# A change to a kernel

A Trainium2 kernel in raw Bass. Each change is traced through the code before it is run; then its result is given, and at the end why.

## The inputs

From the reference program:

~~~python
kernel_name = 'mk_adaln_d1_jaxref_r4_555c22'
~~~

The reference program's inputs, by name, type and shape:

~~~text
L0_attn_x: float32 [4, 512, 512]
L0_attn_Wq: float32 [512, 2048]
L0_attn_bq: float32 [2048]
L0_attn_Wk: float32 [512, 2048]
L0_attn_bk: float32 [2048]
L0_attn_Wv: float32 [512, 2048]
L0_attn_bv: float32 [2048]
L0_attn_Wo: float32 [2048, 512]
L0_attn_bo: float32 [512]
L0_ffn_gate_weight: float32 [8, 512]
L0_ffn_w_gate: float32 [8, 352, 512]
L0_ffn_w_up: float32 [8, 352, 512]
L0_ffn_w_down: float32 [8, 512, 352]
L0_ffn_sw_gate: float32 [704, 512]
L0_ffn_sw_up: float32 [704, 512]
L0_ffn_sw_down: float32 [512, 704]
L0_c: float32 [4, 512]
L0_wmod: float32 [512, 3072]
~~~

## The kernel

This version passes the check below. Parts that the changes do not touch are left out, as marked.

~~~python
from contextlib import ExitStack
import numpy as np
import concourse.bass as bass
from concourse import mybir
F32 = mybir.dt.float32
F32R = mybir.dt.float32r
I32 = mybir.dt.int32
U32 = mybir.dt.uint32
ALU = mybir.AluOpType
ACT = mybir.ActivationFunctionType
AX_X = mybir.AxisListType.X
P = 128
D = 512
DC = D // P
B = 4
T = 512
TT = T // P
NT = B * TT
N = B * T
H = 16
HP = H // 2
HD = H * P
NIT = HP * B
TRI = TT * (TT + 1) // 2 * P
E = 8
F = 352
FC = 3
FK = [P, P, F - 2 * P]
NX = E + 2
WG, WU, WD = 0, DC * F, 2 * DC * F
WE = 2 * DC * F + FC * D
NCH = 4 * NIT
CH = NX * WE // NCH
NSLOT = 2 * NT + E - 1
NB1 = 6
NB2 = NT - NB1
R0 = NT + NB1
Z0 = R0 + NSLOT
NJ = Z0 + NB2
NOH = 40
WGA = F + E
WUA = DC * WGA
# ... lines 43 to 48 left out
EPS = 1e-5
assert CH * NCH == NX * WE and NSLOT % 2 == 1 and R0 % 2 == 0 and NB1 % 2 == 0 and F == sum(FK)
# ... lines 51 to 57 stand in the diff
PT_AT = [0, T, 2 * T]
PT_BANKS = [4, 5, 0]
# ... lines 60 to 78 left out
def half_banks(v):
    return [6, 7, 0, 1, 2, 3, 6] if v == 0 else [BANK_SEQ[(7 * (v - 1) + k) % 8] for k in range(7)]
# ... lines 81 to 86 stand in the diff
    half(0)
    plain(2)
    plain(3)
    for v in range(1, NV):
        half(v)
# ... lines 92 to 111 left out
def adaln_layer(nc, x, wq, bq, wk, bk, wv, bv, wo, bo, gate_t, wexp, c_t, wmod, ident_in, causal_in,
                tri_in, coef_in, out):
    ctx = ExitStack()
    with ctx:
# ... lines 116 to 125 left out
        wx_hi_d = dram("experts_hi", (P, NX * WE))
        wx_lo_d = dram("experts_lo", (P, NX * WE))
        rows_d = dram("ffn_rows", (N, D))
        y_d = dram("slot_results", (NSLOT * P, D))
        bank = [ctx.enter_context(nc.psum_tensor(f"bank{i}", [P, T], F32)) for i in range(8)]
# ... lines 131 to 153 left out
        raw = [chunks(k * DC * 2 * P, "c n", c=DC, n=2 * P) for k in range(2)]
# ... lines 155 to 186 left out
        def t_part(j, k, which):
            if j == 1:
                return (h_hi, h_lo)[which][:, (2 * k + 1) * DC:(2 * k + 1) * DC + 2, :]
            at = 6 * which + {3: 0, 4: 2, 2: 4}[j]
# ... lines 191 to 198 left out
        wv_raw = sbuf(s2, "wv_raw", [P, DC, 2 * P])
        q_raw = sbuf(s2, "q_raw", [P, H, 64])
        wv_hi = sbuf(s2, "wv_hi", [P, DC, 2 * P], F32R)
        wv_lo = sbuf(s2, "wv_lo", [P, DC, 2 * P], F32R)
# ... lines 203 to 206 left out
        wo_raw = sbuf(s2, "wo_raw", [P, 2, D])
# ... lines 208 to 219 left out
        wo_hi = sbuf(s2, "wo_hi", [P, 2, D], F32R)
        wo_lo = sbuf(s2, "wo_lo", [P, 2, D], F32R)
        ch_raw = sbuf(s2, "ch_raw", [P, 2, CH])
        ch_hi = sbuf(s2, "ch_hi", [P, 2, CH], F32R)
        ch_lo = sbuf(s2, "ch_lo", [P, 2, CH], F32R)
# ... lines 225 to 233 left out
        h2 = sbuf(s3, "h2", [P, TT, D])
        xin = sbuf(s3, "xin", [P, 2, D])
# ... lines 236 to 238 left out
        g_raw = sbuf(s3, "g_raw", [P, DC, E])
# ... lines 240 to 274 left out
        g_hi, g_lo = (w[:, 0:WUA].rearrange("p (c n) -> p c n", c=DC)[:, :, F:WGA] for w in (w_hi, w_lo))
# ... lines 276 to 278 left out
        const_ld = sem("const_ld")
# ... lines 280 to 322 left out
        wv_ld = sem("wv_ld")
        wo_ld = sem("wo_ld")
        k_ld = [sem("k_ld_even"), sem("k_ld_odd")]
        wv_ok = sem("wv_ok")
        wv_hi_ok = sem("wv_hi_ok")
        wo_ok = sem("wo_ok")
        acc_ok = sem("acc_ok")
        q_ld = sem("q_ld")
        q_ok = sem("q_split")
        v_full = sem("v_full")
        v_hi_ok = sem("v_hi_ok")
        v_ok = sem("v_ok")
        s_full = sem("s_full")
# ... lines 336 to 338 left out
        s_exp = sem("s_exp")
# ... lines 340 to 343 left out
        pt_ok = sem("pt_ok")
# ... lines 345 to 348 left out
        wo_add = sem("wo_add")
        ch_ld = [sem("ch_ld0"), sem("ch_ld1")]
        ch_ok = sem("ch_ok")
        ch_st = [sem("ch_st0"), sem("ch_st1")]
        bo_ld = sem("bo_ld")
        mods_ld = [sem(f"mods_ld{b}") for b in range(B)]
        we_ld = [sem(f"shared_ld{k}") for k in range(3)]
# ... lines 356 to 363 left out
        g_hi_ok = sem("g_hi_ok")
        h2_ok = sem("h2_ok")
        h2_st = sem("h2_st")
        g_ok = sem("g_ok")
# ... lines 368 to 370 left out
        xin_ld = [sem("xin_ld0"), sem("xin_ld1")]
        xg_ld = [sem("x_gathered0"), sem("x_gathered1")]
        xt_full = sem("xt_full")
# ... lines 374 to 407 left out
        def wait_apart(eng, *waits):
            waits = [(s, v if isinstance(v, int) else eng.to_reg(v)) for s, v in waits]
            eng.wait_ge(c_ld, 16)
            for s, v in waits:
                eng.wait_ge(s, v)
# ... lines 413 to 416 left out
        def walk_steps(eng, step):
            step(0, 0, True, False)
            with eng.Fori(0, HP - 1) as p:
                for b in range(1, B):
                    step(p, b, False, False)
                step(p + 1, 0, False, False)
            for b in range(1, B):
                step(HP - 1, b, False, b == B - 1)
# ... lines 425 to 431 left out
        rows_t = rows_d.rearrange("(t p) d -> p t d", p=P)
# ... lines 433 to 444 left out
        def _(sp):
# ... lines 446 to 492 left out
            def half(v):
# ... lines 494 to 513 left out
                else:
                    kv = K_NO[v]
                    for k, (done, count, b, h) in enumerate(((k22_ok, kv + 1, b1, 1), (kl_ok, 3 * kv + 1, b0, 0),
                                                             (kl_ok, 3 * kv + 2, b1, 0), (kl_ok, 3 * kv + 3, b0, 1))):
                        e = (4 * kv + k) % 3
                        sp.wait_ge(done, count)
# ... lines 520 to 522 left out
                if v == NV - 3:
                    sp.wait_ge(w_full, 7 * (NV - 2))
                    sp.dma_start(wv_raw[:, :, :], wv_v[:, :, 0:2 * P]).then_inc(wv_ld, 16)
# ... lines 526 to 535 left out
            def load_q(p, b):
                sp.dma_start(q_raw[:, :, :], q_v[:, b, :, bass.ds(p * 64, 64)]).then_inc(q_ld, 16)
            def load_k(n, s):
                sp.dma_start(k_both[s][:, :, :, :].bitcast(F32).rearrange("p k h t -> p (k h t)").unsqueeze(1),
                             k_v[:, bass.ds(n, 1), :]).then_inc(k_ld[s], 16)
# ... lines 541 to 545 left out
            sp.dma_start(wo_raw[:, :, :], wo_v[:, 0:2, :]).then_inc(wo_ld, 16)
            for s in range(2):
                sp.dma_start(ch_raw[:, s, :], wexp[:, s * CH:(s + 1) * CH]).then_inc(ch_ld[s], 16)
            def load_mods(b):
                sp.wait_ge(v_full, (NIT - B + b) * 2 + 2)
                sp.dma_start(mods[:, b, :, :].rearrange("p k d -> p (k d)"),
                             mod_d[b:b + 1, 2 * D:6 * D].to_broadcast([P, 4 * D])).then_inc(mods_ld[b], 16)
            def load_xr(b):
# ... lines 554 to 562 stand in the diff
                    if k == 0:
                        sp.dma_start(w[:, 0:WUA].bitcast(F32).rearrange("p (c n) -> p c n", c=DC)[:, :, 0:F],
                                     wx_d[:, src].rearrange("p (c n) -> p c n", c=DC)).then_inc(we_ld[k], 16)
                    else:
                        to = slice(at + DC * E, end + DC * E)
                        sp.dma_start(w[:, to].bitcast(F32), wx_d[:, src]).then_inc(we_ld[k], 16)
            def step(p, b, first, last):
                n = p * B + b
                tail = b - 1 if isinstance(p, int) and p == HP - 1 else -1
                if tail == 2:
                    sp.wait_ge(wv_ok, HP)
                    sp.wait_ge(q_ok, NIT * 2)
# ... lines 575 to 617 stand in the diff
            walk_steps(sp, step)
            load_mods(3)
            load_xr(3)
            def load_w(e, s):
                sp.dma_start(w_hi[:, s * W1:s * W1 + WE].bitcast(F32), wx_hi_d[:, e * WE:(e + 1) * WE]).then_inc(w_ld[s], 16)
# ... lines 623 to 630 stand in the diff
            sp.wait_ge(y_full, NT)
            load_w(0, 0)
            sp.wait_ge(tab_ok, 1)
            def routed(r, k):
                n = r + R0
                nxt = sp.value_load(tab[0:1, 3, bass.ds(r, 1)], min_val=1, max_val=E + 1)
# ... lines 637 to 646 left out
            def store_y(r, s):
                sp.wait_ge(y_ev, r + 1)
                sp.dma_start(y_t[:, bass.ds(r, 1), :], y_sb[:, s, :].unsqueeze(1)).then_inc(y_st[s], 16)
# ... lines 650 to 661 left out
        def _(pool):
# ... lines 663 to 667 left out
            def sums(i):
# ... lines 669 to 673 left out
                pool.tensor_tensor(s_raw[:, 2], w11, w21, ALU.subtract).then_inc(sum_ok, 1)
                pool.wait_ge(sum_ok, k + 1)
                pool.tensor_tensor(s_raw[:, 1], s_raw[:, 0], w11, ALU.subtract).then_inc(sum_ok, 1)
                pool.wait_ge(sum_ok, k + 3)
                pool.tensor_tensor(s_raw[:, 3], w12, s_raw[:, 1], ALU.subtract).then_inc(sum_ok, 1)
# ... lines 679 to 686 left out
            q_nat_hi = q_hi[:, :, :].rearrange("p h (r j) -> p h r j", j=H)
            q_nat_lo = q_lo[:, :, :].rearrange("p h (r j) -> p h r j", j=H)
            q_in = q_raw[:, :, :].rearrange("p j (h r) -> p h r j", h=2)
            def run(what, base):
                for k, (raw, hi, lo, waits, done) in enumerate(what):
                    wait_apart(pool, *waits)
                    pool.tensor_copy(hi, raw).then_inc(split_hi, 1)
                    pool.wait_ge(split_hi, base + (k + 1))
                    pool.tensor_tensor(lo, raw, hi.bitcast(F32), ALU.subtract).then_inc(done, 1)
            def half(v):
                if v in SUMS:
                    sums(SUMS[v])
                if v in K_NO:
                    if v == NV - 1:
                        pool.wait_ge(w_full, 7 * NV)
                        run([(q_in[:, 0], q_nat_hi[:, 0], q_nat_lo[:, 0], [(q_ld, 16)], q_ok),
                             (q_in[:, 1], q_nat_hi[:, 1], q_nat_lo[:, 1], [], q_ok)], 0)
                    for k, src in ((1, e1_s), (2, ct[0]), (3, ct[1])):
                        n = 4 * K_NO[v] + k
                        e = n % 3
# ... lines 707 to 716 stand in the diff
                pool.wait_ge(k_st[e], 16 * len([k for k in range(4 * NK) if k % 3 == e]))
            def c_pre(b):
                def scaled(t):
                    a = acc[:, b * TT + t, :]
                    pool.wait_ge(wo_add, (NIT - B + b) * TT + t + 1)
                    pool.tensor_tensor(a, a, mods[:, b, 0, :], ALU.mult).then_inc(x1_scaled, 1)
                pool.wait_ge(mods_ld[b], 16)
                scaled(0)
                for t in range(TT):
                    if t + 1 < TT:
                        scaled(t + 1)
                    a = acc[:, b * TT + t, :]
                    pool.wait_ge(x1_scaled, b * TT + t + 1)
                    pool.wait_ge(xr_ld, b * 16 + 16)
                    ins = pool.tensor_tensor(a, a, xr[:, t, :], ALU.add)
                ins.then_inc(x1_ok, 1)
            def c_seed_of(b):
                pool.wait_ge(c_var, b + 1)
                pool.tensor_tensor(rs0[:, :], ve[:, :], mh[:, :], ALU.pow).then_inc(c_seed, 1)
                pool.wait_ge(c_seed, b * C_SEED + 1)
                pool.tensor_tensor(nt1[:, :], rs0[:, :], rs0[:, :], ALU.mult).then_inc(c_seed, 1)
                pool.wait_ge(c_seed, b * C_SEED + 2)
                pool.tensor_tensor(nt2[:, :], nt1[:, :], ve[:, :], ALU.mult).then_inc(c_seed, 1)
                pool.wait_ge(c_seed, b * C_SEED + 3)
                pool.tensor_scalar(nt1[:, :], nt2[:, :], -0.5, 1.5, ALU.mult, ALU.add).then_inc(c_seed, 1)
                pool.wait_ge(c_seed, b * C_SEED + 4)
# ... lines 743 to 785 stand in the diff
            def add_y(t, n, s):
                wait_apart(pool, (y_gb, n + 1))
                pool.tensor_tensor(acc[:, bass.ds(t, 1), :], acc[:, bass.ds(t, 1), :], y_sb[:, s, :].unsqueeze(1),
                                   ALU.add).then_inc(y_add, 1)
            def quad0(b, hidden, first):
# ... lines 791 to 804 left out
            add_shared(NT - 1)
            add_shared(NT)
# ... lines 807 to 813 stand in the diff
                pool.indirect_dma_start(
                    out=xin[:, n % 2, :], out_offset=None, in_=rows_d,
                    in_offset=bass.IndirectOffsetOnAxis(ap=ids[:, r:r + 1], axis=0),
                    bounds_check=N - 1, oob_is_err=True).then_inc(xg_ld[n % 2], 16)
            gather_x(0)
            for n in range(NT + 3, R0 - 2):
# ... lines 820 to 848 left out
        def _(act):
# ... lines 850 to 885 left out
            def batch(b):
# ... lines 887 to 922 left out
            def half(v):
                i, s = HALVES[v]
                kind, pair = UNITS[i]
                if v:
                    act.wait_ge(half_ok, sum_count(v - 1, C11))
                    if v - 1 in K_NO:
                        act.wait_ge(kl_ok, 3 * K_NO[v - 1] + 1)
                else:
                    act.wait_ge(wq0_ok, 1)
                act.wait_ge(w_full, 7 * v + 1)
                act.activation(e1_s, bank[half_banks(v)[0]][:, :], ACT.Copy).then_inc(e1_ok, 1)
                if v in PREPARE:
                    unit_high(PREPARE[v])
                if v == 0:
                    batch(2)
                if v == NV - 3:
                    act.wait_ge(bo_ld, 16)
                    act.wait_ge(ul_ok, 2 * NU)
                    bias_rows(0)
                if v == NV - 2:
                    act.wait_ge(mod_full, 6)
                    bias_rows(3)
                if kind == "k":
                    for k, (done, src) in enumerate(((C22, g_s), (C11, e1_s), (C12, ct[0]), (C21, ct[1]))):
                        n = 4 * K_NO[v] + k
                        if n == 4 * NK - 1:
                            act.activation(ln_rs0[:, 0, 0:1], ident[:, 0:1], ACT.Exp)
                        if n >= 3:
                            act.wait_ge(k_st[n % 3], 16 * (n // 3))
                        elif n == 0:
                            act.wait_ge(t_ok, 8)
                        act.wait_ge(half_ok, sum_count(v, done))
                        act.activation(ring[n % 3][:, 0, :], src, ACT.Copy).then_inc(kh_ok, 1)
            stage1_order(plain, half)
            stage1_over(act)
            def step(p, b, first, last):
                n = p * B + b
                def exps(i, m):
# ... lines 961 to 964 left out
                    for r in rows:
                        at = ROW_AT[r] - ROW_AT[rows[0]]
# ... lines 967 to 970 left out
                    ins.then_inc(s_exp, 1)
# ... lines 972 to 978 left out
                def v_part(g):
                    if g == 0 and not first:
                        act.wait_ge(o_full, n * 2)
                    act.wait_ge(v_full, n * 2 + (g + 1))
# ... lines 983 to 990 left out
                def o_part(h):
                    free = [(wo_full, n * TT)] if h == 0 and not first else []
                    wait_apart(act, *free, (o_full, n * 2 + (h + 1)))
                    act.activation(o_hi[:, h, :], bank[6 + h][:, :], ACT.Identity,
                                   bias=bv_c[:, bass.ds(p * 2 + h, 1)]).then_inc(o_hi_ok, 1)
# ... lines 996 to 1015 left out
                if first:
# ... lines 1017 to 1019 left out
                else:
# ... lines 1021 to 1026 stand in the diff
                o_part(1)
                if not last:
                    exps(1, n + 1)
# ... lines 1030 to 1040 stand in the diff
                    act.activation(lg[:, bass.ds(n, 1), :], bank[0][:, F:WGA].unsqueeze(1), ACT.Copy).then_inc(lg_ok, 1)
                act.activation(gate_s[:, s, :], bank[0][:, 0:F], ACT.Silu).then_inc(silu_ok, 1)
                if prev:
                    ht_part(n - 1)
                if nxt:
                    if not (isinstance(n, int) and n == 0):
# ... lines 1047 to 1053 stand in the diff
                    y_part(n - 1, 1 - s)
            def ht_part(m):
# ... lines 1056 to 1059 left out
            def y_part(m, s):
                act.wait_ge(y_full, m + 1)
                if not (isinstance(m, int) and m < R0 + 2):
                    act.wait_ge(y_st[s], (m - (R0 + s)) * 8)
                act.activation(y_sb[:, s, :], bank[4 + s][:, :], ACT.Copy).then_inc(y_ev, 1)
            def weigh_first(i):
# ... lines 1066 to 1073 stand in the diff
                act.activation(sc[:, tiles, :], ra[:, tiles, :], ACT.Exp).then_inc(rt_exp, 1)
            def quad0(b, first):
                for i in range(TT):
                    n = b * TT + i
                    job(n, i % 2, None if first and i == 0 else "shared", True,
                        n + 3, b + 1 if i == 1 else None, True)
            quad0(0, True)
            with act.Fori(1, B - 1) as b:
                quad0(b, False)
            job(NT - 4, 0, "shared", True, NT - 1, None, True)
            scores(0)
            for n in range(NT - 3, NT):
                job(n, n % 2, "shared", True, n + 3 - NT, None, True)
            scores(1)
            for n in range(NT, R0):
                job(n, n % 2, "shared", True, n + 3 - NT if n + 3 < R0 else None)
            job(R0, 0, "shared", True)
            act.wait_ge(y_add, R0)
# ... lines 1092 to 1105 left out
        def _(pe):
            def mm3(dst, terms):
                k, last = 0, 3 * len(terms) - 1
# ... lines 1109 to 1133 left out
            pe.wait_ge(const_ld, 5 * 16)
# ... lines 1135 to 1160 left out
            def half(v):
                i, s = HALVES[v]
                k = (i + 1) % 2
                to = half_banks(v)
# ... lines 1165 to 1174 left out
                at = 2 * s * DC
# ... lines 1176 to 1181 left out
                def t_rows(j):
                    hi, lo = (t_part(j, s, which) for which in range(2))
# ... lines 1184 to 1220 left out
            def out_tile(m, pair, i, after):
                if i == 0:
                    pe.wait_ge(wo_ok, pair + 1)
                    pe.wait_ge(o_ok, m * 2 + 2)
                if after:
                    pe.wait_ge(*after)
                mm3(bank[out_banks(m)[i]][:, :],
                    [(o_hi[:, h, i * P:(i + 1) * P], o_lo[:, h, i * P:(i + 1) * P],
                      wo_hi[:, h, :], wo_lo[:, h, :]) for h in range(2)]).then_inc(wo_full, 1)
            def step(p, b, first, last):
                n = p * B + b
                def scores(i, m, s):
                    h, rows = i // 3, S_PARTS[i % 3]
                    if i % 3 == 0:
                        if i == 0:
                            to = b if m is n else b + 1
# ... lines 1237 to 1240 left out
                    for r in rows:
                        w = (r + 1) * P
                        at = ROW_AT[r] - ROW_AT[rows[0]]
# ... lines 1244 to 1248 left out
                def values(t):
# ... lines 1250 to 1260 left out
                    if i == 1:
                        ins.then_inc(v_full, 1)
                def turn(h):
                    pe.wait_ge(p_ok, n * 6 + (3 * h + 3))
                    for g, blocks in enumerate(PT_GROUPS):
                        if h or g < 2:
                            if not (first and h == 0):
                                pe.wait_ge(pt_ok, n * 6 + (3 * h + g - 2))
                        else:
                            pe.wait_ge(*((v_ok, 1) if first else (wo_add, n * TT)))
# ... lines 1271 to 1276 left out
                def weigh(h):
                    if not first:
                        pe.wait_ge(o_ok, n * 2 + (h - 1))
                    for g, blocks in enumerate(PT_GROUPS):
                        pe.wait_ge(pt_ok, n * 6 + (3 * h + g + 1))
                        pe.wait_ge(v_ok, n * 2 + (1 if g == 0 else 2))
# ... lines 1283 to 1313 left out
                if not first:
                    values(2)
                    values(3)
# ... lines 1317 to 1327 stand in the diff
                    pe.wait_ge(xt_ok, n)
# ... lines 1329 to 1334 stand in the diff
                if not (isinstance(n, int) and n == 0):
                    pe.wait_ge((silu_ok, mid_ok)[which], n)
                at = (WG, WUA if route else WU)[which]
                width = WGA if route and which == 0 else F
                mm3(bank[which][:, 0:width],
                    [(xt_hi[:, s, c, :], xt_lo[:, s, c, :], w_hi[:, wcol(wofs, at + c * width, width)],
                      w_lo[:, wcol(wofs, at + c * width, width)]) for c in range(DC)])\
                    .then_inc((gt_full, up_full)[which], 1)
# ... lines 1343 to 1354 left out
            def down(m, s, wofs, free, at=WD):
# ... lines 1356 to 1358 left out
                mm3(bank[4 + s][:, :],
                    [(ht_hi[0:FK[f], f, :], ht_lo[0:FK[f], f, :], w_hi[0:FK[f], wcol(wofs, at + f * D, D)],
                      w_lo[0:FK[f], wcol(wofs, at + f * D, D)]) for f in range(FC)]).then_inc(y_full, 1)
            def job(n, s, wofs, prev_ofs, route=False, prev=True, nxt=True, free=None, up_ld=None, prev_at=WD,
                    gathered=False):
                half(n, s, wofs, 0, route)
                if up_ld:
                    pe.wait_ge(*up_ld)
                if prev:
                    turn_mid(n - 1, 1 - s)
                half(n, s, wofs, 1, route)
                if nxt:
# ... lines 1371 to 1393 stand in the diff
            job(3, 1, 0, 0, route=True, free=(y_gb, 1), prev_at=WDA)
            with pe.Fori(2, NT // 2) as j:
                for k in range(2):
                    job(j * 2 + k, k, 0, 0, route=True, free=(y_gb, j * 2 + (k - 2)), prev_at=WDA)
# ... lines 1398 to 1423 left out
            def routed(j):
                for k in range(2):
# ... lines 1426 to 1429 left out
                    at = offset(r)
# ... lines 1431 to 1452 left out
        def _(dve):
# ... lines 1454 to 1503 left out
            def h_low(b, i):
                dve.wait_ge(hhi_ok, b * TT + (i + 1))
                to = (slice(None), slice(b * DC, (b + 1) * DC), slice(i * P, (i + 1) * P))
# ... lines 1507 to 1557 left out
            def half(v):
# ... lines 1559 to 1617 left out
                if v == NV - 2:
# ... lines 1619 to 1621 left out
                    dve.tensor_tensor(wv_lo[:, :, :], wv_raw[:, :, :], wv_hi[:, :, :].bitcast(F32), ALU.subtract)\
                       .then_inc(wv_ok, 1)
# ... lines 1624 to 1635 left out
            def low(dst, src, hi, bias, done):
                if bias is None:
                    dve.tensor_tensor(dst, src, hi.bitcast(F32), ALU.subtract).then_inc(done, 1)
                else:
                    dve.scalar_tensor_tensor(out=dst, in0=src, scalar=bias, in1=hi.bitcast(F32),
                                             op0=ALU.add, op1=ALU.subtract).then_inc(done, 1)
            def step(p, b, first, last):
                n = p * B + b
                def maxima(i, m):
                    h, rows = i // 3, S_PARTS[i % 3]
                    dve.wait_ge(s_full, m * 6 + (i + 1))
# ... lines 1647 to 1654 left out
                    for r in rows:
                        at = ROW_AT[r] - ROW_AT[rows[0]]
# ... lines 1657 to 1663 left out
                def invert(i, m):
                    h, rows = i // 3, S_PARTS[i % 3]
                    dve.wait_ge(s_exp, m * 6 + (i + 1))
# ... lines 1667 to 1672 left out
                def pt_part(h, g):
                    dve.wait_ge(pt_hi_ok, n * 6 + (3 * h + g + 1))
                    cols = slice(PT_AT[g], PT_AT[g] + PT_LEN[g])
                    low(pt_lo[:, h, cols], bank[PT_BANKS[g]][:, 0:PT_LEN[g]], pt_hi[:, h, cols], None, pt_ok)
                def o_part(h):
                    dve.wait_ge(o_hi_ok, n * 2 + (h + 1))
                    low(o_lo[:, h, :], bank[6 + h][:, :], o_hi[:, h, :], bv_c[:, bass.ds(p * 2 + h, 1)], o_ok)
                def add(i):
                    if not first:
# ... lines 1682 to 1688 stand in the diff
                    maxima(0, n)
                    maxima(1, n)
                    invert(0, n)
                if not first:
# ... lines 1693 to 1695 left out
                add(0)
                add(1)
# ... lines 1698 to 1730 stand in the diff
                if not last:
                    invert(0, n + 1)
# ... lines 1733 to 1739 stand in the diff
                dve.wait_ge(wo_full, m * TT + (i + 1))
                t = b * TT + i
                src = bank[out_banks(m)[i]]
                dve.tensor_tensor(acc[:, t, :], acc[:, t, :], src[:, :], ALU.add).then_inc(wo_add, 1)
            def c_stats(b, t):
                dve.wait_ge(x1_ok, b + 1)
                dve.bn_stats(stat[:, t, :], acc[:, b * TT + t, :]).then_inc(c_stat, 1)
            def c_moments(b):
                dve.wait_ge(c_stat, b * TT + TT)
                for t in range(TT):
                    ins = dve.bn_aggr(mv[:, t, :], stat[:, t, :])
                ins.then_inc(c_chain, 1)
                dve.wait_ge(c_chain, b + 1)
                dve.tensor_scalar(ve[:, :], mv[:, :, 1], EPS, None, ALU.add).then_inc(c_var, 1)
# ... lines 1754 to 1775 stand in the diff
                    ins = dve.tensor_tensor(ht_lo[0:FK[f], f, :], bank[3][0:FK[f], f * P:(f + 1) * P],
                                            ht_hi[0:FK[f], f, :].bitcast(F32), ALU.subtract)
                ins.then_inc(ht_ok, 1)
            def gb_row(b):
                return mods[:, bass.ds(b, 1), 3, :]
# ... lines 1781 to 1786 left out
            def job(n, s, prev, nxt, b_prev=None, after_xt=None):
                if prev:
                    ht_part(n - 1)
                dve.wait_ge(up_full, n + 1)
                dve.wait_ge(silu_ok, n + 1)
                if not (isinstance(n, int) and n < 2):
                    dve.wait_ge(ht_full, n - 1)
                dve.tensor_tensor(h_mid[:, s, :], gate_s[:, s, :], bank[1][:, 0:F], ALU.mult).then_inc(mid_ok, 1)
                if nxt:
                    xt_part(n + 1, 1 - s)
                if after_xt:
# ... lines 1798 to 1814 stand in the diff
                    if i == 1:
                        c_moments(b + 2)
                    if i == 2:
                        c_rstd(b + 2)
                        c_rows(b + 2, 0)
# ... lines 1820 to 1836 left out
            def less_max(tiles):
                dve.wait_ge(lg_ok, tiles.stop)
                link(dve.tensor_reduce(r1[:, 0, tiles], lg[:, tiles, :], AX_X, ALU.max))
                dve.tensor_tensor(ra[:, tiles, :], lg[:, tiles, :], bt(r1[:, 0, tiles], tiles),
                                  ALU.subtract).then_inc(rt_sub, 1)
# ... lines 1842 to 1868 left out
            count = bank[7][:, NT * E:2 * NT * E].rearrange("p (t e) -> p e t", e=E)
# ... lines 1870 to 1928 left out
            def table():
                count, odd, all_ = (j_f[:, k, 1:] for k in range(3))
# ... lines 1931 to 1939 left out
                dve.tensor_tensor(tab[:, 4, :], j_f[:, 4, 1:], tab[:, 5, :], ALU.subtract).then_inc(tab_ok, 1)
# ... lines 1941 to 1956 left out
            position(0)
            position(1)
# ... lines 1959 to 1965 stand in the diff
            tile_match(1)
# ... lines 1967 to 1987 left out
            def add_last(i):
                a = h2[:, i % TT, :]
                k = GATHER[i] - NB1
                dve.wait_ge(y_full, Z0 + k + 1)
                dve.tensor_tensor(a, a, bank[4 + (Z0 + k) % 2][:, :], ALU.add).then_inc(y_gb, 1)
                dve.wait_ge(y_gb, R0 + k + 1)
# ... lines 1994 to 2024 left out
        for at, w in ((WG, g), (WU, u)):
# ... lines 2026 to 2057 left out
~~~

## The check

Each version is built for the chip and then run in the instruction-level simulator with its race detector on. The run must end, and the outputs must be finite and agree with the reference within bounds. A version can fail by a data race, a semaphore race, a deadlock, NaN or inf, wrong values, a read of memory that it has not written, or a refusal by the build. The simulator fills memory that was never written with NaN and refuses most reads of bytes that still belong to an earlier tile.

## Change 1, to the kernel above

~~~diff
--- before.py
+++ after.py
@@ -51,7 +51,7 @@
 GATHER = [t for k in range(NB1) for t in (NB1 + k, k)] + list(range(2 * NB1, NT))
 TOKENS_AT = [NT + 2, NT + 3]
 def out_banks(m):
-    return [0, 1, 6, 7] if isinstance(m, int) and m == NIT - 1 else [1, 0, 1, 0]
+    return [6, 7, 4, 5] if isinstance(m, int) and m == NIT - 1 else [1, 0, 1, 0]
 ROUTES = [slice(0, NT - TT), slice(NT - TT, NT)]
 ROW_AT = [r * (r + 1) // 2 * P for r in range(TT)]
 PT_GROUPS = [[(0, 0)], [(1, 0), (3, (TT - 1) * P)], [(2, 0)]]
@@ -81,6 +81,12 @@
 G_SUM, W_SUM, U_SUM, C22, C11, C12, C21 = 1, 2, 3, 4, 5, 6, 7
 def sum_count(v, what):
     return 7 * v + what
+def chunks_of(p, b, first):
+    if first:
+        return 0, 2
+    if isinstance(p, int) and p == HP - 1 and b:
+        return 0, 0
+    return (-2, 2, 7, 12)[b], (4, 5, 5, 4)[b]
 def stage1_order(plain, half):
     plain(0)
     plain(1)
@@ -554,9 +560,9 @@
                 if b:
                     sp.wait_ge(x1_ok, b)
                 sp.dma_start(xr[:, :, :], x_t[:, b * TT:(b + 1) * TT, :]).then_inc(xr_ld, 16)
-            def store_h2(b):
-                sp.wait_ge(h2_ok, b * TT + TT)
-                sp.dma_start(rows_t[:, b * TT:(b + 1) * TT, :], h2[:, :, :]).then_inc(h2_st, 16)
+            def store_h2(b, lo=0, hi=TT):
+                sp.wait_ge(h2_ok, b * TT + hi)
+                sp.dma_start(rows_t[:, b * TT + lo:b * TT + hi, :], h2[:, lo:hi, :]).then_inc(h2_st, 16)
             def load_shared(k, at, end):
                 src = slice(E * WE + at, E * WE + end)
                 for w, wx_d in ((w_hi, wx_hi_d), (w_lo, wx_lo_d)):
@@ -575,43 +581,60 @@
                     sp.dma_start(g_raw[:, :, :], gate_t.rearrange("(c p) e -> p c e", p=P)).then_inc(const_ld, 16)
                     sp.dma_start(tri[:, :], tri_in).then_inc(const_ld, 16)
                     sp.dma_start(coef[:, :], coef_in).then_inc(const_ld, 16)
-                if not last:
-                    if not first:
-                        sp.wait_ge(s_full, n * 6)
-                        load_k(n + 1, (b + 1) % 2)
-                    sp.wait_ge(q_ok, n * 2 + 2)
-                    load_q(p if b < B - 1 else p + 1, (b + 1) % B)
+                at, count = chunks_of(p, b, first)
+                def load_chunk(q):
+                    s = (at + q) % 2
+                    sp.dma_start(ch_raw[:, s, :], wexp[:, bass.ds((p * 18 + (at + q)) * CH, CH)]).then_inc(ch_ld[s], 16)
+                if not first and not last:
+                    sp.wait_ge(s_full, n * 6)
+                    load_k(n + 1, (b + 1) % 2)
+                if first:
+                    sp.wait_ge(q_ok, 2)
+                    load_q(0, 1)
+                if b == 1 and count:
+                    for q in range(2):
+                        sp.wait_ge(ch_ok, p * 18 + (at + q - 1))
+                        load_chunk(q)
+                if tail >= 0:
+                    load_mods(tail)
+                    load_xr(tail)
                 if b == 1 and not (isinstance(p, int) and p == HP - 1):
                     nxt = (p + 1) * 2 * P
                     sp.wait_ge(wv_ok, p + 1)
                     sp.dma_start(wv_raw[:, :, :], wv_v[:, :, bass.ds(nxt, 2 * P)]).then_inc(wv_ld, 16)
                     sp.wait_ge(wo_ok, p + 1)
                     sp.dma_start(wo_raw[:, :, :], wo_v[:, bass.ds((p + 1) * 2, 2), :]).then_inc(wo_ld, 16)
-                for q in range(4):
-                    c, s = n * 4 + q, q % 2
-                    sp.wait_ge(ch_ok, c + 1)
-                    sp.dma_start(wx_hi_d[:, bass.ds(c * CH, CH)], ch_hi[:, s, :].bitcast(F32)).then_inc(ch_st[s], 16)
-                    sp.dma_start(wx_lo_d[:, bass.ds(c * CH, CH)], ch_lo[:, s, :].bitcast(F32)).then_inc(ch_st[s], 16)
-                    if not (last and q >= 2):
-                        sp.dma_start(ch_raw[:, s, :], wexp[:, bass.ds((c + 2) * CH, CH)]).then_inc(ch_ld[s], 16)
-                    if tail >= 0 and q == 0:
-                        load_mods(tail)
-                        if tail < 2:
-                            load_xr(tail)
-                    if last and q == 1:
-                        store_h2(0)
-                        load_xr(tail)
-                        sp.wait_ge(v_full, NIT * 2)
-                        sp.wait_ge(h2_st, 16)
-                        for k in range(2):
-                            sp.dma_start(xin[:, k, :].unsqueeze(1), rows_t[:, k:k + 1, :]).then_inc(xin_ld[k], 16)
-                    if last and q == 2:
-                        sp.wait_ge(v_full, NIT * 2)
-                        for k in range(2):
-                            sp.wait_ge(ch_st[k], 16 * (NCH - 4))
-                        load_shared(0, WG, WU)
-                        load_shared(1, WU, WD)
-                        load_shared(2, WD, WE)
+                def chunk(q):
+                    s, to = (at + q) % 2, bass.ds((p * 18 + (at + q)) * CH, CH)
+                    sp.wait_ge(ch_ok, p * 18 + (at + q + 1))
+                    sp.dma_start(wx_hi_d[:, to], ch_hi[:, s, :].bitcast(F32)).then_inc(ch_st[s], 16)
+                    sp.dma_start(wx_lo_d[:, to], ch_lo[:, s, :].bitcast(F32)).then_inc(ch_st[s], 16)
+                    if not first and (b or q < count - 2):
+                        load_chunk(q + 2)
+                for q in range(min(count, 2)):
+                    chunk(q)
+                if not last and tail != 1:
+                    sp.wait_ge(q_ok, n * 2 + 4)
+                    load_q(p if b < B - 2 else p + 1, (b + 2) % B)
+                for q in range(2, count):
+                    chunk(q)
+                if last:
+                    store_h2(0, 0, 1)
+                    store_h2(0, 1, 2)
+                    sp.wait_ge(v_full, (NIT - 1) * 2)
+                    for k in range(2):
+                        sp.wait_ge(h2_st, 16 * (k + 1))
+                        sp.dma_start(xin[:, k, :].unsqueeze(1), rows_t[:, k:k + 1, :]).then_inc(xin_ld[k], 16)
+                    sp.wait_ge(v_full, NIT * 2)
+                    for k in range(2):
+                        sp.wait_ge(ch_st[k], 16 * NCH)
+                    load_shared(0, WG, WU)
+                    load_shared(1, WU, WD)
+                    load_shared(2, WD, WE)
+                    store_h2(0, 2, TT)
+                    sp.wait_ge(h2_st, 16 * 3)
+                    sp.wait_ge(xt_full, 1)
+                    sp.dma_start(xin[:, 0, :].unsqueeze(1), rows_t[:, 2:3, :]).then_inc(xin_ld[0], 16)
             sp.wait_ge(mod_st, 4 * 16)
             for e in range(3):
                 sp.wait_ge(k_st[e], 16 * stored(e, NK))
@@ -623,8 +646,6 @@
                 sp.dma_start(w_lo[:, s * W1:s * W1 + WE].bitcast(F32), wx_lo_d[:, e * WE:(e + 1) * WE]).then_inc(w_ld[s], 16)
             store_h2(1)
             sp.wait_ge(wo_add, NIT * TT)
-            for k in range(2):
-                sp.wait_ge(ch_st[k], 16 * NCH)
             load_w(E + 1, 1)
             store_h2(2)
             store_h2(3)
@@ -707,10 +728,12 @@
                         pool.wait_ge(kh_ok, n + 1)
                         pool.tensor_tensor(ring[e][:, 1, :], src, ring[e][:, 0, :].bitcast(F32),
                                            ALU.subtract).then_inc(kl_ok, 1)
-            SPB = [7, 6, 6, 7]
-            SPP = sum(SPB)
-            def base_of(p, b):
-                return p * SPP + 2 + sum(SPB[:b])
+            def base_of(p, b, first):
+                if isinstance(p, int) and p == HP - 1 and b:
+                    return 28 * p + (7, 9, 11)[b - 1]
+                if first:
+                    return 2
+                return p * 28 + 7 * b
             stage1_order(lambda b: None, half)
             stage1_over(pool)
             for e in range(3):
@@ -743,43 +766,45 @@
                 pool.tensor_tensor(rstd[:, :], nt1[:, :], rs0[:, :], ALU.mult).then_inc(c_seed, 1)
             def step(p, b, first, last):
                 n = p * B + b
-                base = base_of(p, b)
-                k = 0
+                base = base_of(p, b, first)
+                at, count = chunks_of(p, b, first)
                 at_end = isinstance(p, int) and p == HP - 1
                 tail = b - 1 if at_end else -1
+                k = [base]
+                def split(raw, hi, lo, waits, done):
+                    run([(raw, hi, lo, waits, done)], k[0])
+                    k[0] += 1
                 def split_q(h):
-                    run([(q_in[:, h], q_nat_hi[:, h], q_nat_lo[:, h],
-                                [(q_ld, n * 16 + 32), (s_full, n * 6 + (3 * h + 3))], q_ok)], base + k)
+                    split(q_in[:, h], q_nat_hi[:, h], q_nat_lo[:, h],
+                          [(q_ld, n * 16 + 32), (s_full, n * 6 + (3 * h + 3))], q_ok)
+                def chunk(q):
+                    s = (at + q) % 2
+                    waits = [(ch_ld[s], p * 144 + ((at + q) // 2 + 1) * 16)]
+                    if not first:
+                        waits.append((ch_st[s], p * 288 + (at + q) // 2 * 32))
+                    split(ch_raw[:, s, :], ch_hi[:, s, :], ch_lo[:, s, :], waits, ch_ok)
                 if not last:
                     split_q(0)
-                    k += 1
                 if b == 0:
                     waits = [(wo_ld, p * 16 + 16)]
                     if not first:
                         waits.append((wo_full, n * TT))
-                    run([(wo_raw[:, :, :], wo_hi[:, :, :], wo_lo[:, :, :], waits, wo_ok)], base + k)
-                    k += 1
-                for q in range(4):
-                    c, s = n * 4 + q, q % 2
-                    waits = [(ch_ld[s], n * 32 + (q // 2 + 1) * 16)]
-                    if not (first and q < 2):
-                        waits.append((ch_st[s], n * 64 + (q // 2) * 32))
-                    run([(ch_raw[:, s, :], ch_hi[:, s, :], ch_lo[:, s, :], waits, ch_ok)], base + k)
-                    k += 1
-                    if q == 1 and not last:
-                        split_q(1)
-                        k += 1
-                    if q == 1 and b == 3 and not at_end:
-                        run([(wv_raw[:, :, :], wv_hi[:, :, :], wv_lo[:, :, :],
-                                    [(wv_ld, p * 16 + 32), (v_full, n * 2 + 2)], wv_ok)], base + k)
-                        k += 1
-                    if q == 1 and tail == 1:
-                        c_seed_of(0)
+                    split(wo_raw[:, :, :], wo_hi[:, :, :], wo_lo[:, :, :], waits, wo_ok)
+                for q in range(min(count, 2)):
+                    chunk(q)
+                if not last:
+                    split_q(1)
+                if b == 3 and not at_end:
+                    split(wv_raw[:, :, :], wv_hi[:, :, :], wv_lo[:, :, :],
+                          [(wv_ld, p * 16 + 32), (v_full, n * 2 + 2)], wv_ok)
+                if tail == 1:
+                    c_seed_of(0)
+                for q in range(2, count):
+                    chunk(q)
+                if tail >= 0:
+                    c_pre(tail)
                 if last:
                     c_seed_of(1)
-                if tail >= 0:
-                    c_pre(tail)
-                assert at_end or k == SPB[b]
             walk_steps(pool, step)
             pool.wait_ge(wo_add, NIT * TT)
             pool.memset(ones[:, :], 1.0).then_inc(ones_ok, 1)
@@ -807,7 +832,7 @@
             for n in range(NT + 1, NT + 3):
                 add_shared(n)
             pool.wait_ge(ids_ok, 1)
-            pool.wait_ge(h2_st, 16 * B)
+            pool.wait_ge(h2_st, 16 * B + 32)
             def gather_x(r):
                 n = r + R0
                 pool.wait_ge(xt_full, n - 1)
@@ -1021,6 +1046,8 @@
                     v_part(1)
                 for g in range(3):
                     pt_part(1, g)
+                if last:
+                    xt_part(0, 0)
                 o_part(0)
                 if not last:
                     exps(0, n + 1)
@@ -1030,11 +1057,11 @@
                     normalise(0, n + 1)
             def load_xin(m, s, tile):
                 act.dma_start(xin[:, s, :].unsqueeze(1), rows_t[:, bass.ds(tile, 1), :]).then_inc(xin_ld[s], 16)
-            walk_steps(act, step)
             def xt_part(n, s):
                 act.wait_ge(xt_full, n + 1)
                 act.activation(xt_hi[:, s], bank[2][:, :].rearrange("p (c n) -> p c n", c=DC), ACT.Copy)\
                    .then_inc(xt_hi_ok, 1)
+            walk_steps(act, step)
             def job(n, s, prev, nxt, tile=None, batch=None, route=False):
                 act.wait_ge(gt_full, n + 1)
                 if route:
@@ -1047,7 +1074,7 @@
                         act.wait_ge(up_full, n)
                     xt_part(n + 1, 1 - s)
                 if batch is not None:
-                    wait_apart(act, (h2_st, batch * 16 + 16))
+                    wait_apart(act, (h2_st, batch * 16 + 48))
                 if tile is not None:
                     load_xin(n + 3, 1 - s, tile)
                 if prev == "routed":
@@ -1066,8 +1093,6 @@
                 act.wait_ge(g_ld[i % TT], 32 * (i // TT + 1))
                 act.activation(xr[:, i % TT, :], xr[:, i % TT, :], ACT.Copy,
                                scale=top_w[:, 0, GATHER[i]:GATHER[i] + 1]).then_inc(f_w1, 1)
-            xt_part(0, 0)
-            load_xin(2, 0, 2)
             def scores(k):
                 tiles = ROUTES[k]
                 act.wait_ge(rt_sub, k + 1)
@@ -1317,11 +1342,12 @@
                 turn(1)
                 if not last:
                     scores(0, n + 1, there)
+                else:
+                    turn_rows(0, 0, loaded(0, 0, False))
                 weigh(0)
                 if not last:
                     scores(1, n + 1, there)
                 weigh(1)
-            walk_steps(pe, step)
             def turn_rows(n, s, rows_in):
                 pe.wait_ge(*rows_in)
                 if not (isinstance(n, int) and n == 0):
@@ -1329,6 +1355,13 @@
                 for c in range(DC):
                     ins = pe.transpose(bank[2][:, c * P:(c + 1) * P], xin[:, s, c * P:(c + 1) * P], ident[:, :])
                 ins.then_inc(xt_full, 1)
+            def loaded(m, s, gathered):
+                if gathered or isinstance(m, int) and R0 <= m < Z0:
+                    return xg_ld[s], (m - R0 - s) * 8 + 16
+                if isinstance(m, int) and m >= Z0:
+                    return xin_ld[s], R0 * 8 + (m - Z0) // 2 * 16 + 16
+                return xin_ld[s], (m - s) * 8 + 16
+            walk_steps(pe, step)
             def half(n, s, wofs, which, route):
                 if which == 0:
                     pe.wait_ge(xt_ok, n + 1)
@@ -1371,23 +1404,15 @@
                     turn_rows(n + 1, 1 - s, loaded(n + 1, 1 - s, gathered))
                 if prev:
                     down(n - 1, 1 - s, prev_ofs, free, prev_at)
-            def loaded(m, s, gathered):
-                if gathered or isinstance(m, int) and R0 <= m < Z0:
-                    return xg_ld[s], (m - R0 - s) * 8 + 16
-                if isinstance(m, int) and m >= Z0:
-                    return xin_ld[s], R0 * 8 + (m - Z0) // 2 * 16 + 16
-                return xin_ld[s], (m - s) * 8 + 16
-            pe.wait_ge(s_exp, NIT * 6)
-            turn_rows(0, 0, loaded(0, 0, False))
-            out_tile(NIT - 1, HP - 1, 0, (v_ok, 2 * NIT - 1))
-            out_tile(NIT - 1, HP - 1, 1, (v_ok, 2 * NIT))
-            out_tile(NIT - 1, HP - 1, 2, None)
-            out_tile(NIT - 1, HP - 1, 3, None)
-            pe.wait_ge(pt_ok, NIT * 6)
-            pe.wait_ge(wo_add, NIT * TT - 2)
             pe.wait_ge(g_ok, 1)
             pe.wait_ge(we_ld[0], 32)
-            job(0, 0, 0, 0, route=True, prev=False, up_ld=(we_ld[1], 32))
+            half(0, 0, 0, 0, True)
+            for i in range(TT):
+                out_tile(NIT - 1, HP - 1, i, None)
+            pe.wait_ge(we_ld[1], 32)
+            half(0, 0, 0, 1, True)
+            turn_rows(1, 1, loaded(1, 1, False))
+            pe.wait_ge(wo_add, NIT * TT)
             pe.wait_ge(we_ld[2], 32)
             job(1, 1, 0, 0, route=True, prev_at=WDA)
             job(2, 0, 0, 0, route=True, prev_at=WDA)
@@ -1682,7 +1707,6 @@
                         add_out(n - 1, (b - 1) % B, i)
                 norm2 = isinstance(p, int) and p == HP - 1 and b == 2
                 norm3 = isinstance(p, int) and p == HP - 1 and b == 3
-                norm = norm2 or norm3
                 if first:
                     v_part(0)
                     v_part(1)
@@ -1698,33 +1722,36 @@
                 invert(2, n)
                 maxima(3, n)
                 add(2)
-                if norm:
-                    c_stats(b - 2, 0)
                 invert(3, n)
                 maxima(4, n)
                 add(3)
-                if norm:
-                    c_stats(b - 2, 1)
                 invert(4, n)
                 maxima(5, n)
-                if norm3:
-                    c_rows(0, 2)
-                    c_rows(0, 3)
-                if norm:
-                    c_stats(b - 2, 2)
-                    c_stats(b - 2, 3)
-                    c_moments(b - 2)
                 pt_part(0, 0)
                 pt_part(0, 1)
                 invert(5, n)
                 pt_part(0, 2)
+                if norm2:
+                    c_stats(0, 0)
+                    c_stats(0, 1)
+                if norm3:
+                    c_rows(0, 1)
                 if not first:
                     v_part(1)
                 for g in range(3):
                     pt_part(1, g)
                 if not last:
                     maxima(0, n + 1)
+                if norm2:
+                    c_stats(0, 2)
+                    c_stats(0, 3)
+                    c_moments(0)
+                if last:
+                    gate_columns()
+                    xt_part(0, 0)
                 o_part(0)
+                if norm3:
+                    c_rows(0, 2)
                 if not last:
                     maxima(1, n + 1)
                 o_part(1)
@@ -1733,7 +1760,8 @@
                 if norm2:
                     c_rstd(0)
                     c_rows(0, 0)
-                    c_rows(0, 1)
+                if norm3:
+                    c_rows(0, 3)
                 if first:
                     dve.wait_ge(acc_ok, B)
             def add_out(m, b, i):
@@ -1754,22 +1782,23 @@
             def c_rstd(b):
                 dve.wait_ge(c_seed, b * C_SEED + C_SEED)
                 if b:
-                    dve.wait_ge(h2_st, b * 16)
+                    dve.wait_ge(h2_st, b * 16 + 32)
             def c_rows(b, t):
                 dve.scalar_tensor_tensor(out=h2[:, t, :], in0=acc[:, b * TT + t, :], scalar=mv[:, t, 0:1],
                                          in1=mods[:, b, 2, :], op0=ALU.subtract, op1=ALU.mult).then_inc(c_xn, 1)
                 dve.wait_ge(c_xn, b * TT + (t + 1))
                 dve.scalar_tensor_tensor(out=h2[:, t, :], in0=h2[:, t, :], scalar=rstd[:, t:t + 1],
                                          in1=mods[:, b, 1, :], op0=ALU.mult, op1=ALU.add).then_inc(h2_ok, 1)
-            walk_steps(dve, step)
-            dve.wait_ge(const_ld, 16 * 8)
-            dve.tensor_copy(g_hi[:, :, :], g_raw[:, :, :]).then_inc(g_hi_ok, 1)
-            dve.wait_ge(g_hi_ok, 1)
-            dve.tensor_tensor(g_lo[:, :, :], g_raw[:, :, :], g_hi[:, :, :].bitcast(F32), ALU.subtract)\
-                .then_inc(g_ok, 1)
+            def gate_columns():
+                dve.wait_ge(const_ld, 16 * 8)
+                dve.tensor_copy(g_hi[:, :, :], g_raw[:, :, :]).then_inc(g_hi_ok, 1)
+                dve.wait_ge(g_hi_ok, 1)
+                dve.tensor_tensor(g_lo[:, :, :], g_raw[:, :, :], g_hi[:, :, :].bitcast(F32), ALU.subtract)\
+                    .then_inc(g_ok, 1)
             def xt_part(n, s):
                 dve.wait_ge(xt_hi_ok, n + 1)
                 low(xt_lo[:, s], bank[2][:, :].rearrange("p (c n) -> p c n", c=DC), xt_hi[:, s], None, xt_ok)
+            walk_steps(dve, step)
             def ht_part(m):
                 dve.wait_ge(ht_hi_ok, m + 1)
                 for f in range(FC):
@@ -1798,17 +1827,19 @@
                     after_xt()
                 if prev == "shared":
                     y_part(n - 1, 1 - s, b_prev)
-            c_rstd(1)
-            add_out(NIT - 1, B - 1, 0)
-            xt_part(0, 0)
-            for i in range(1, TT):
+            for i in range(TT):
                 add_out(NIT - 1, B - 1, i)
-                c_rows(1, i - 1)
-            c_rows(1, TT - 1)
+            for t in range(TT):
+                c_stats(1, t)
+            c_moments(1)
             def quad0(b):
                 for i in range(TT):
                     n = b * TT + i
                     job(n, i % 2, None if n == 0 else "shared", True, b_prev=b if i else b - 1)
+                    if n == 0:
+                        c_rstd(1)
+                        for t in range(TT):
+                            c_rows(1, t)
                     if i == 0:
                         for t in range(TT):
                             c_stats(b + 2, t)
@@ -1959,7 +1990,7 @@
             parts(0)
             parts(1)
             dve.wait_ge(x1_ok, B)
-            dve.wait_ge(h2_st, 16 * B)
+            dve.wait_ge(h2_st, 16 * B + 32)
             tile_match(0)
             lanes(0, 0)
             shared_job(NT + 2, lambda: lanes(0, 1))
~~~

### Trace

1. Hunks in order.
 - `out_banks(31)` becomes `[6,7,4,5]`.
 - `chunks_of` gives uneven expert chunks per step.
 - `store_h2` takes a tile range.
 - SP `step`: new chunk walk, q loaded two steps ahead, and batch 0's h2 stored in three DMAs on `h2_st`. SP also loads xin tiles 0, 1 and 2.
 - SP: the late `ch_st` waits go.
 - Pool: new `base_of`, split order and `c_pre`/`c_seed_of` order. The gather wait becomes `16 * B + 32`.
 - ACT: `xt_part(0, 0)` moves into the last step, the batch wait becomes `batch * 16 + 48`, and `load_xin(2, 0, 2)` goes.
 - PE: `turn_rows(0, 0)` moves into the last step, and job 0 is unrolled around the out tiles.
 - DVE: stats, rows, gate columns and xt 0 move. The `h2_st` counts grow by 32.

2. Do the chunks cover 0..127? First: 0,1. p=0: b=1 takes 2..6, b=2 takes 7..11, b=3 takes 12..15. p=1, b=0 takes 18-2=16..19. At p=7, b=0 they are 124..127, and b≥1 has count 0. All 128 are met once. For chunk c=18p+at+q, `p * 144 + ((at + q) // 2 + 1) * 16` is (c//2+1)*16; for at=-2, p=1 it is 144, chunk 16's ninth load on slot 0. `p * 288 + (at + q) // 2 * 32` counts all earlier stores of the slot. The final `16 * NCH` = 2048 = 64·32.

3. Is each raw slot loaded in time and only when free? `load_chunk(q + 2)` follows `ch_ok` of the same slot's chunk. Steps b=1..3 load up to relative 17, the next b=0 loads two more (`q < count - 2`), and b=1 begins by loading relative 2 and 3 after `ch_ok` 18p+1 and 18p+2. p=6, b=3 loads up to 125; p=7, b=0 loads 126 and 127. Closed.

4. Split bases: an ordinary p must total 28. b=0: two q, one wo, four chunks = 7. b=1: 2+5=7. b=2: 7. b=3: two q, one wv, four chunks = 7. First starts at 2 and does 2+1+2=5, giving 7, which is b=1's base. At p=7: b=0 ends at 28p+7, then 9, then 11. These match `(7, 9, 11)`.

5. q prefetch: `load_q(0, 1)` comes first, and step n loads n+2 after `q_ok` 2n+4, that is after q n+1 is split. Step 29 loads 31, step 30 (`tail` 1) loads none. Pool waits `n * 16 + 32`, which is n+2 loads. No cycle appears: Pool splits q before the chunks that SP handles after its wait.

6. Tail norms. Step 30: `c_stats(0, …)` needs `x1_ok` 1 from step 29's `c_pre(0)`. `c_moments(0)` follows `maxima(0, 31)`, whose q comes from splits Pool does before `c_seed_of(0)`. Rows 0,1,2,3 run in order, so `c_xn` counts hold. `c_moments(1)` runs after all out adds; Pool waits for it only after `c_pre(2)`, and the PE out tiles do not need Pool's seed. No deadlock.

7. PSUM. `out_tile(31, 0)` waits `o_ok` 64, so banks 6 and 7 have been read, and DVE's `pt_part` reads of banks 4 and 5 precede `o_part` in its queue. `turn_rows(0, 0)` writes bank 2 after `turn(1)` waited `p_ok` 192, which follows the exps. `half(0, …)` writes bank 0 after `xt_ok` 1, issued behind `pt_part(1, 2)`. Bank 4 for `down(0)` follows `wo_add` 128. These close.

8. xin is now filled after `v_full` 62 instead of 64. Which older buffer lies beneath xin is in left-out lines, so that stays open.

9. `h2_st` counts: batch 0 gives 48, total 96 = `16 * B + 32`. `c_rstd(1)` waits 48, `batch * 16 + 48` gives 64 for batch 1. The totals agree. But can `wait_ge(h2_st, 16)` be met by a mixture? `store_h2(0, 0, 1)` and `store_h2(0, 1, 2)` are both issued before it, and the second waits only for `h2_ok` 2, not for the first store. The Trainium skill's DMA page warns that two DMAs in flight on one semaphore can fill a partial count between them. The load of tile 0 can then pass early. This is a possible semaphore race, although tile 0's store is normally issued a good part of a step earlier.

10. Who orders reads of tiles 2 and 3 of `rows_d`? Both are written by `store_h2(0, 2, TT)`, issued by SP after the three `load_shared` calls. Tile 2 is read by SP after `wait_ge(h2_st, 16 * 3)`; closed. Tile 3 is read by ACT in job 0: `quad0(0, True)` calls `job(0, 0, None, True, 3, None, True)`, which runs `load_xin(n + 3, 1 - s, tile)` = `load_xin(3, 1, 3)`. `batch` is None there, because `b + 1 if i == 1` applies only to i=1, so ACT has no `h2_st` wait.

11. Is there an indirect order? Before that load ACT waits `gt_full` 1 and, in `xt_part(1, 1)`, `xt_full` 2. `xt_full` 2 comes from PE's `turn_rows(1, 1)`, which needs `xin_ld[1]` 16, `we_ld[0]` 32, `we_ld[1]` 32, `g_ok`, `xt_ok` 1 and `o_ok`. SP issued the xin[1] load and all three shared loads before the tile 2..3 store, so they say nothing about it. `g_ok` and `xt_ok` come from DVE in step 31, which waits on no `h2_st`. DVE's `c_rstd(1)`, the first DVE wait for 48, follows job 0's `xt_part(1, 1)` and does not hold ACT. PE meets SP's tile 2 load (`xin_ld[0]` 32) only in job 1. No path runs from the third store's completion to ACT's read.

12. Before the change this was ordered: the single `store_h2(0)` was followed by `wait_ge(h2_st, 16)` before the xin loads, so `xin_ld` carried all four tiles. The split kept that order for tile 1 and restored it for tile 2 on SP; tile 3, on the ACT queue, lost it. The skill states that DMAs are ordered by completion semaphores, not by engine queues.

13. Weighing: the missing order on DRAM tile 3 holds on every schedule: an SP write against an ACT read of `rows_d`. The `h2_st` 16 wait is met earlier but depends on whether increments of two stores on one queue count as mixed. The forecast is a data race, with a semaphore race as the runner-up.

Verdict before the run: it fails with a data race (chance of passing: 9 in 100).

### Result

The version failed with a semaphore race.

~~~text
SemaphoreRace: SP (I-763) waits for semaphore $208 h2_st >= 16, which can be met by SP (I-758) (incremented it to 16) and also by SP (I-760) (incremented it to 32): on hardware the wait may pass after either.
~~~

## Trying a fix

Steps 9 and 10 found the two faults. Step 9: I-763 is the wait for `h2_st` 16, I-758 and I-760 are the stores of tiles 0 and 1, both issued before it. Each wait must precede the next store. Step 10: ACT's `load_xin(3, 1, 3)` still needs count 48.

~~~diff
--- before.py
+++ after.py
@@ -620,8 +620,7 @@
                     chunk(q)
                 if last:
-                    store_h2(0, 0, 1)
-                    store_h2(0, 1, 2)
                     sp.wait_ge(v_full, (NIT - 1) * 2)
                     for k in range(2):
+                        store_h2(0, k, k + 1)
                         sp.wait_ge(h2_st, 16 * (k + 1))
                         sp.dma_start(xin[:, k, :].unsqueeze(1), rows_t[:, k:k + 1, :]).then_inc(xin_ld[k], 16)
@@ -1102,5 +1101,5 @@
                     n = b * TT + i
                     job(n, i % 2, None if first and i == 0 else "shared", True,
-                        n + 3, b + 1 if i == 1 else None, True)
+                        n + 3, b + 1 if i == 1 else 0 if first and i == 0 else None, True)
             quad0(0, True)
             with act.Fori(1, B - 1) as b:
~~~

SP passes 16 before it issues tile 1's store and 32 before the last one, so each count has one source. Job 0 on ACT waits for `0 * 16 + 48`, which covers tile 3; the store for 64 follows SP's own wait for 48. Neither wait closes a cycle, since DVE fills all four h2 tiles within step 31. The remaining risk is memory beneath `xin`, `xt_hi` and the gate columns, now written earlier, whose former users stand in left-out lines. Chance of passing: 64 in 100.

The patched version passed the check.

The run confirms a build without the reported race and without deadlock; it was not run on a chip. The patch cures the fault and gives up the overlap of tile 0's and tile 1's stores. No run tested the ACT wait alone. "Each wait must precede the next store" is too strong: separate semaphores would also do. "DVE fills all four h2 tiles within step 31" is false: `c_rows(0, 0)` stands under `norm2`, in step 30.

## Why change 1 failed

The rule is on the Trainium skill's DMA page: with two DMAs in flight on one semaphore, a wait for the first's count can pass before its data has landed, and one issuing queue does not order completions. A chip could therefore load xin tile 0 from `rows_d` bytes not yet stored; that was not run. Before the change, a single `store_h2(0)` preceded `wait_ge(h2_st, 16)`.

The trace in hindsight. Step 9 found the reported fault with the right lines and skill rule, but called it only "a possible semaphore race", softened by "normally issued a good part of a step earlier". Step 13 then ranked it behind the tile 3 race because it "depends on whether increments of two stores on one queue count as mixed". The page cited in step 9 had settled that: completion is not FIFO per issuing engine. It should have been called a sure fault. It is also met first: SP passes this wait before it issues the xin loads that ACT's read of tile 3 follows.

Steps 10 to 12 name a second fault that this message does not show. No `h2_st` wait stands before ACT's load in the printed code, so the finding is likely sound. The passing run does not prove it, since no run tested the added wait alone.

To carry over. When one DMA store is split into several on the same semaphore, check that each intermediate count that is waited for can be met only by the stores it counts. That holds if the next store is issued after the wait or after the counted stores have completed; a semaphore of its own for each store also does. Check too that every reader of a piece, on any queue, is ordered, directly or through another wait, behind a count that covers that piece.
